# A change to a kernel

A Trainium2 kernel in Tile for eight cores. Each change is traced through the code before it is run; then its result is given, and at the end why.

## The inputs

From the reference program:

~~~python
kernel_name = 'mk_xattn_ffn_d1_seqx_r4_61f9c6'
~~~

The reference program's inputs, by name, type and shape, before any split over the cores:

~~~text
x: bfloat16 [4, 1024, 256]
ctx_1024: bfloat16 [4, 77, 256]
L0_xattn_Wq: bfloat16 [256, 256]
L0_xattn_bq: bfloat16 [256]
L0_xattn_Wk: bfloat16 [256, 256]
L0_xattn_bk: bfloat16 [256]
L0_xattn_Wv: bfloat16 [256, 256]
L0_xattn_bv: bfloat16 [256]
L0_xattn_Wo: bfloat16 [256, 256]
L0_xattn_bo: bfloat16 [256]
L0_ffn_w_fc: bfloat16 [1024, 256]
L0_ffn_b_fc: bfloat16 [1024]
L0_ffn_w_proj: bfloat16 [256, 1024]
L0_ffn_b_proj: bfloat16 [256]
~~~

## The kernel

This version passes the check below.

~~~python
import numpy as np
import ml_dtypes
from concourse import mybir
from concourse.libnrt import PhysicalAddress, get_dma_mask_from_physical, logical_to_physical_core_id
from concourse.kernels.custom_comms.operand import DstId, remote_transfer
DT = mybir.dt
ALU = mybir.AluOpType
ACTF = mybir.ActivationFunctionType
AX = mybir.AxisListType
BF, F16, F32, I32 = DT.bfloat16, DT.float16, DT.float32, DT.int32
GROUPS = [list(range(8))]
NK = 77
GH = [6, 6, 4]
GOFF = [0, 512, 1024]
NT = 11
def tile_info():
    info = []
    for j in range(NT):
        g = min(j // 4, 2)
        c = j * 128 - GOFF[g]
        h0 = sum(GH[:g]) + c // NK
        info.append((g, c, min(h0, 13)))
    return info
INFO = tile_info()
def constants():
    p = np.arange(128)
    cb = np.zeros((128, 6, 160), np.float32)
    cb[p, 0, p] = 1.0
    cb[p, 1, 28 + p % 4] = -1.0
    cb[p, 1, 60 + p % 4] = -1.0
    cb[p, 2, 4 + p // 32] = -1.0
    cb[p, 2, 36 + p // 32] = -1.0
    cb[4, 3, 64] = 1.0
    cb[5, 4, 64] = 1.0
    cb[2, 5, :] = 1.0
    ch = np.zeros((128, 176), np.float32)
    ch[p, p] = 1.0
    for j, (g, c, hb) in enumerate(INFO):
        f = c + p
        head = np.where(f < GH[g] * NK, sum(GH[:g]) + f // NK, -1)
        for i in range(3):
            ch[:, 128 + 3 * j + i] = head == hb + i
    for hl in range(6):
        ch[:96, 161 + hl] = p[:96] // 16 == hl
    kr = np.zeros((32, 1408), np.float32)
    for g in range(3):
        for hl in range(GH[g]):
            kr[sum(GH[:g]) + hl, GOFF[g] + hl * NK:GOFF[g] + (hl + 1) * NK] = 1.0
    cb = cb.astype(ml_dtypes.bfloat16)
    cc = np.concatenate([cb[:, 0, 0:128], ch.astype(np.float16).view(ml_dtypes.bfloat16)], axis=1)
    return cb[:, 1:6], cc, kr.astype(np.float16)
def input_shard_spec():
    eight = ("core_a", "core_b", "hbm")
    return {
        "x": (("core_a", "core_b"), "hbm", None),
        "ctx_1024": (("core_a", "core_b"), None, None),
        "L0_ffn_w_fc": (eight, None),
        "L0_ffn_b_fc": (eight,),
        "L0_ffn_w_proj": (None, eight),
    }
class Event:
    def __init__(self):
        self.time = None
TUNE = {}
class Thread:
    def __init__(self, gen, prio, ready):
        args = {k: v for k, v in gen.gi_frame.f_locals.items() if isinstance(v, (int, str))}
        self.key = gen.__name__ + "".join(" %s=%s" % kv for kv in sorted(args.items()))
        self.picks = 0
        prio += TUNE.get(self.key, 0)
        self.gen, self.prio, self.ready, self.last = gen, prio, ready, None
        self.req, self.value, self.done = None, None, Event()
class Planner:
    HOP = 180
    SAME = 130
    BIAS = 250
    NEAR = 150
    def __init__(self, banks):
        self.free = {e: 0 for e in ("PE", "DVE", "ACT", "POOL", "SP")}
        self.banks = banks
        self.at = [0] * len(banks)
        self.threads = []
        self.idle = None
    def spawn(self, gen, prio=0, ready=0):
        th = Thread(gen, prio, ready)
        self.threads.append(th)
        self.step(th)
        return th.done
    def step(self, th):
        while True:
            try:
                req = th.gen.send(th.value)
            except StopIteration:
                th.done.time = th.ready
                self.threads.remove(th)
                return
            th.value = None
            if req[0] == "pick":
                th.value = TUNE.get("%s#%d" % (th.key, th.picks), req[1])
                th.picks += 1
            elif req[0] == "free":
                self.at[req[1][1]] = th.ready
            elif req[0] == "set":
                req[1].time = th.ready
            elif req[0] == "delay":
                th.ready += req[1]
            elif req[0] == "at":
                th.ready = max(th.ready, req[1])
            elif req[0] == "spawn":
                th.value = [self.spawn(g, req[1], th.ready) for g in req[2]]
            else:
                th.req = req
                return
    def candidate(self, th):
        kind = th.req[0]
        if kind == "wait":
            if any(e.time is None for e in th.req[1:]):
                return None
            return max([th.ready] + [e.time for e in th.req[1:]])
        if kind == "bank":
            times = [t for t in self.at if t is not None]
            return max(th.ready, min(times)) if times else None
        if kind == "any":
            return self.choose(th)[3]
        return self.start(th, kind)
    def choose(self, th):
        only = TUNE.get("%s#%d" % (th.key, th.picks))
        opts = [(self.start(th, e), e, c) for e, c in th.req[1].items() if only in (None, e)]
        return min((t + c + (self.BIAS if e == "DVE" else 0), e, c, t) for t, e, c in opts)
    def start(self, th, eng):
        lat = 0
        if th.last is not None and not (th.last == eng == "PE"):
            lat = self.SAME if th.last == eng else self.HOP
        return max(th.ready + lat, self.free[eng])
    def run(self):
        while self.threads:
            groups = {}
            for th in self.threads:
                t = self.candidate(th)
                if t is not None:
                    kind = th.req[0]
                    if kind == "any":
                        kind = self.choose(th)[1]
                    groups.setdefault(kind, []).append((t, th.prio, th))
            assert groups, "planner stuck"
            kind = min(groups, key=lambda g: min(c[0] for c in groups[g]))
            first = min(c[0] for c in groups[kind])
            t, _, th = min((c for c in groups[kind] if c[0] <= first + self.NEAR), key=lambda c: (c[1], c[0]))
            kind = th.req[0]
            if kind == "wait":
                th.ready, th.last = t, "X"
            elif kind == "bank":
                k = min((v, i) for i, v in enumerate(self.at) if v is not None)[1]
                self.at[k] = None
                th.ready = t
                th.value = (self.banks[k], k)
            else:
                cost = th.req[1]
                if kind == "any":
                    _, kind, cost, t = self.choose(th)
                    th.value = kind
                    th.picks += 1
                if kind == "PE" and self.idle is not None:
                    self.idle(t - self.free[kind])
                th.ready = t + cost
                self.free[kind] = th.ready
                th.last = kind
            self.step(th)
def kernel(tc, ins, outs):
    nc = tc.nc
    cbn, chn, krn = constants()
    cbd = nc.inline_tensor(cbn, name="cbd")
    chd = nc.inline_tensor(chn, name="chd")
    krd = nc.inline_tensor(krn, name="krd")
    with (
        tc.sbuf_pool(name="const", bufs=1) as cp,
        tc.psum_pool(name="banks", bufs=1) as pp,
        tc.manual_schedule(),
    ):
        body(tc, ins, outs[0], cp, pp, cbd, chd, krd)
def PRIO(stage, i=0):
    base = {"norm": -100, "bcol": -95, "Wq": -90, "Wk": -90, "ctx": -85, "query": -80, "key": -70, "max": 0, "exp": 0,
            "maxg": 3, "table": 22, "weights": 15, "Wv": 5, "Wo": 6, "value": 2, "corr": 30, "attend": 1, "ffn": 40}
    step = {"norm": 6, "query": 8, "key": 1}
    return base[stage] + step.get(stage, 10) * i
def body(tc, ins, out, cp, pp, cbd, chd, krd):
    nc = tc.nc
    V, S, P, T, Y = nc.vector, nc.scalar, nc.gpsimd, nc.tensor, nc.sync
    banks = [pp.tile([128, 512], F32, name="bank%d" % i)[:] for i in range(8)]
    pl = Planner(banks[:7])
    ENG = {"DVE": nc.vector, "ACT": nc.scalar, "POOL": nc.gpsimd}
    def copy(e, out_, in_):
        (S.copy if e == "ACT" else ENG[e].tensor_copy)(out_, in_)
    warm = cp.tile([128, 512], BF, name="warm")
    V.memset(warm[:], 0.0)
    def idle(gap):
        for _ in range(int((gap - 150) // 260)):
            T.matmul(banks[7][:, 0:256], warm[:, 0:128], warm[:, 0:256], start=True, stop=True)
    def bc(ap2, k):
        return ap2.unsqueeze(2).to_broadcast([ap2.shape[0], ap2.shape[1], k])
    def vw(bank, dt, n):
        ap = bank[0]
        if dt != F32:
            ap = ap.bitcast(dt)
        return ap[:, 0:n]
    def tile(shape, dt, name):
        return cp.tile(shape, dt, name=name)
    cb = tile([128, 5, 160], BF, "cb")
    cc = tile([128, 304], BF, "cc")
    xt = [tile([128, 2, 256], BF, "xt%d" % h) for h in range(2)]
    ctxn = tile([NK, 256], BF, "ctxn")
    wraw = tile([128, 512], BF, "wraw")
    wnat = {nm: tile([128, 2, 256], BF, "nat" + nm) for nm in ("Wk", "Wq", "Wv", "Wo")}
    browA = tile([128, 288], BF, "browA")
    browB = tile([128, 256], BF, "browB")
    browC = tile([128, 256], BF, "browC")
    bob = tile([128, 256], BF, "bob")
    kb = tile([128, 1408], F16, "kb")
    def wload(eng, nm):
        eng.dma_start(out=wnat[nm][:], in_=ins["L0_xattn_" + nm][:, :].rearrange("(m p) k -> p m k", p=128))
    def bload(eng, br, i, key, n):
        eng.dma_start(out=br[i:i + 1, 0:n], in_=ins[key][:].unsqueeze(0))
    V.memset(browA[:], 0.0)
    V.memset(browB[:], 0.0)
    V.memset(browC[:], 0.0)
    xv = ins["x"][:, :, :].rearrange("b (p t) d -> p (b t) d", t=4)
    Y.dma_start(out=xt[0][:], in_=xv[:, 0:2, :])
    S.dma_start(out=xt[1][:], in_=xv[:, 2:4, :])
    P.dma_start(out=ctxn[:], in_=ins["ctx_1024"][:, :, :].rearrange("b s d -> (b s) d"))
    Y.dma_start(out=cc[:], in_=chd[:, :])
    wload(Y, "Wk")
    wload(Y, "Wq")
    bload(P, browA, 0, "L0_xattn_bk", 256)
    bload(P, browA, 1, "L0_xattn_bq", 256)
    Y.dma_start(out=kb[96:128, :], in_=krd[:, :])
    Y.dma_start(out=wraw[:, 0:256], in_=ins["L0_ffn_w_fc"][:, :])
    Y.dma_start(out=wraw[:, 256:512].rearrange("p (m k) -> p m k", m=2),
                in_=ins["L0_ffn_w_proj"][:, :].rearrange("(m p) k -> p m k", p=128))
    wload(Y, "Wv")
    Y.dma_start(out=cb[:], in_=cbd[:, :, :])
    bload(Y, browB, 2, "L0_xattn_bv", 256)
    Y.dma_start(out=bob[:], in_=ins["L0_xattn_bo"][:].unsqueeze(0).to_broadcast([128, 256]))
    wload(Y, "Wo")
    bload(Y, browC, 5, "L0_ffn_b_fc", 128)
    bload(Y, browC, 4, "L0_ffn_b_proj", 256)
    idb = cc[:, 0:128]
    ch = cc[:, 128:304].bitcast(F16)
    idh = ch[:, 0:128]
    vm = ch[:, 128:161].rearrange("p (j i) -> p j i", i=3)
    mk = ch[0:96, 161:167]
    wqT = tile([128, 2, 3, 128], BF, "wqT")
    V.memset(wqT[:], 0.0)
    sel0 = tile([128, 80], BF, "sel0")
    V.memset(sel0[:], 0.0)
    V.memset(sel0[0:1, :], 1.0)
    bcol = tile([128, 3], F32, "bcol")
    V.memset(bcol[:], 0.0)
    nhalf = tile([128, 4], F32, "nhalf")
    V.memset(nhalf[:], -0.5)
    V.memset(kb[0:96, :], 0.0)
    nmx = tile([128, 4, 128], F16, "nmx")
    V.memset(nmx[:], 0.0)
    nmx = [nmx[:, t, :] for t in range(4)]
    call = tile([128, 8, 128], BF, "call")
    cx = [call[:, t, :] for t in range(4)]
    chid = [call[:, 4 + t, :] for t in range(4)]
    cw = tile([128, 64], BF, "cw")
    for _ in range(7):
        T.matmul(banks[7], warm[:, 0:128], warm[:], start=True, stop=True)
    pl.free.update(PE=3300, DVE=2500, ACT=2700, POOL=2700, SP=7000)
    pl.idle = idle
    ev = {}
    def E(*key):
        return ev.setdefault(key, Event())
    def pow2c(amax, n, c, name, c0=0, width=64):
        e2 = tile([128, n], I32, name)
        yield ("DVE", 78)
        V.tensor_scalar(e2[:], amax.bitcast(I32), 0x7F800000, None, ALU.bitwise_and)
        e = yield ("any", {"DVE": 85, "POOL": 175 + 6.6 * n})
        ENG[e].tensor_scalar(c[:, 0:64].rearrange("p (r b) -> p r b", r=2)[:, :, c0:c0 + n],
                             e2[:].bitcast(F32).unsqueeze(1).to_broadcast([128, 2, n]), 2.0 ** -126, 24.0, ALU.max, ALU.mult)
    xnT = [tile([128, 2, 128], F16, "xnT%d" % t) for t in range(4)]
    qt = tile([128, 3, 512], F16, "qt")
    def norm1(t):
        yield ("at", 2550 + 400 * (t // 2))
        x = xt[t // 2][:, t % 2, :]
        st = tile([128, 6], F32, "l1st%d" % t)
        mv = tile([128, 2], F32, "l1mv%d" % t)
        rs = tile([128, 1], F32, "l1rs%d" % t)
        yield ("DVE", 331)
        V.bn_stats(st[:], x)
        yield ("DVE", 75)
        V.bn_aggr(mv[:], st[:])
        yield ("DVE", 69)
        V.tensor_scalar(rs[:], mv[:, 1:2], 1e-5, None, ALU.add)
        yield ("POOL", 505)
        P.tensor_tensor(rs[:], rs[:], nhalf[:, 0:1], ALU.pow)
        xn = tile([128, 256], F16, "xn%d" % t)
        yield ("DVE", 256)
        V.tensor_scalar(xn[:], x, mv[:, 0:1], rs[:], ALU.subtract, ALU.mult)
        b = yield ("bank",)
        ps = vw(b, F16, 256).rearrange("p (k r) -> p k r", k=2)
        yield ("PE", 130)
        for k in range(2):
            T.transpose(ps[:, k, :], xn[:, k * 128:(k + 1) * 128], idh)
        e = yield ("any", {"ACT": 264, "DVE": 198})
        copy(e, xnT[t][:], ps[:])
        yield ("free", b)
        yield ("set", E("xn", t))
    wT = {}
    def wtrans(nm, at):
        yield ("at", at)
        b = yield ("bank",)
        ps = vw(b, BF, 512).rearrange("p (k n) -> p k n", k=2)
        yield ("PE", 430 if nm in ("Wk", "Wq") else 260)
        for m in range(2):
            for k in range(2):
                T.transpose(ps[:, k, m * 128:(m + 1) * 128], wnat[nm][:, m, k * 128:(k + 1) * 128], idb)
        if nm == "Wq":
            e = yield ("any", {"ACT": 530, "DVE": 410})
            copy(e, wqT[:, :, 0:2, 0:96], ps[:, :, 0:192].rearrange("p k (g c) -> p k g c", g=2))
            copy(e, wqT[:, :, 2, 0:64], ps[:, :, 192:256])
        else:
            w = tile([128, 2, 256], BF, "T" + nm)
            e = yield ("any", {"ACT": 478, "DVE": 335})
            copy(e, w[:], ps[:])
            wT[nm] = w
        yield ("free", b)
        yield ("set", E(nm))
    ctxT = tile([128, 2, 256], BF, "ctxT")
    def ctxtr():
        yield ("at", 3350)
        b = yield ("bank",)
        ps = vw(b, BF, 2 * (NK + 1)).rearrange("p (k n) -> p k n", k=2)
        yield ("PE", 150)
        for k in range(2):
            T.transpose(ps[:, k, 0:NK], ctxn[:, k * 128:(k + 1) * 128], idb[0:NK, 0:NK])
        e = yield ("any", {"DVE": 370, "ACT": 520})
        for k in range(2):
            copy(e, ctxT[:, k, 0:3 * NK].rearrange("p (r n) -> p r n", r=3), ps[:, k, 0:NK].unsqueeze(1).to_broadcast([128, 3, NK]))
        yield ("free", b)
        yield ("set", E("ctx"))
    def bcols():
        yield ("at", 4300)
        b = yield ("bank",)
        ps = vw(b, F32, 18).rearrange("p (g i) -> p g i", g=3)[0:96]
        yield ("PE", 30)
        for g in range(3):
            T.matmul(ps[:, g, :], browA[:, 96 * g:96 * g + 96], idb[:, 0:6], start=True, stop=True)
        yield ("DVE", 70)
        V.tensor_scalar(bcol[0:96, 0:3], ps[:, :, 1], 0.25, None, ALU.mult)
        yield ("free", b)
        yield ("set", E("bcol"))
    def keys(g):
        yield ("at", 4300)
        yield ("wait", E("Wk"), E("ctx"))
        m = GH[g] * 16
        b = yield ("bank",)
        ps = vw(b, F32, NK)
        yield ("PE", 130)
        for k in range(2):
            T.matmul(ps[0:m, :], wT["Wk"][:, k, 96 * g:96 * g + m], ctxT[:, k, 0:NK], start=k == 0, stop=False)
        T.matmul(ps[0:m, :], browA[:, 96 * g:96 * g + m], sel0[:, 0:NK], start=False, stop=True)
        yield ("DVE", 65 + GH[g] * 81)
        V.tensor_tensor(kb[0:m, GOFF[g]:GOFF[g] + GH[g] * NK].rearrange("p (h k) -> p h k", k=NK),
                             ps[0:m, :].unsqueeze(1).to_broadcast([m, GH[g], NK]), bc(mk[0:m, 0:GH[g]], NK), ALU.mult)
        yield ("free", b)
        yield ("set", E("k", g))
    UNITS = [(0, 1), (1, 2), (2, 4)]
    def query(u, g):
        t0, t1 = UNITS[u]
        yield ("wait", E("Wq"), E("bcol"), *[E("xn", t) for t in range(t0, t1)])
        w = 128 * (t1 - t0)
        b = yield ("bank",)
        ps = vw(b, F32, w)
        yield ("PE", 1.05 * w)
        for t in range(t0, t1):
            for k in range(2):
                T.matmul(ps[:, 128 * (t - t0):128 * (t - t0) + 128], wqT[:, k, g, :], xnT[t][:, k, :], start=k == 0, stop=k == 1)
        e = yield ("any", {"ACT": 145 + 0.833 * w, "DVE": 130 + w})
        if e == "ACT":
            S.activation(qt[:, g, 128 * t0:128 * t1], ps, ACTF.Identity, bias=bcol[:, g:g + 1], scale=0.25)
        else:
            V.tensor_scalar(qt[:, g, 128 * t0:128 * t1], ps, 0.25, bcol[:, g:g + 1], ALU.mult, ALU.add)
        yield ("free", b)
        for t in range(t0, t1):
            yield ("set", E("q", t, g))
    def maxima(t):
        yield ("wait", *[E("max", t, g) for g in range(3)])
        b = yield ("bank",)
        ps = vw(b, F16, 128)
        yield ("PE", 60)
        T.transpose(ps, nmx[t], idh)
        e = yield ("any", {"DVE": 265, "ACT": 370})
        copy(e, qt[96:128, :, t * 128:(t + 1) * 128], ps[96:128, :].unsqueeze(1).to_broadcast([32, 3, 128]))
        yield ("free", b)
        yield ("set", E("m", t))
    def maxg(t, g):
        yield ("wait", E("q", t, g), E("k", g))
        n = GH[g] * NK
        b = yield ("bank",)
        ps = vw(b, F32, n)
        yield ("PE", n * 0.52)
        T.matmul(ps, qt[:, g, t * 128:(t + 1) * 128], kb[:, GOFF[g]:GOFF[g] + n], start=True, stop=True)
        yield ("DVE", 65 + n * 1.04)
        V.tensor_reduce(nmx[t][:, 96 + 6 * g:96 + 6 * g + GH[g]], ps.rearrange("p (h k) -> p h k", k=NK), AX.X, ALU.max, negate=True)
        yield ("free", b)
        yield ("set", E("max", t, g))
    pt = tile([128, NT, 512], F16, "pt")
    def exps(t):
        yield ("wait", E("m", t))
        done = yield ("spawn", PRIO("exp", t), [expq(t, j0) for j0 in range(0, NT, 4)])
        yield ("wait", *done)
        yield ("set", E("e", t))
    def expq(t, j0):
        n = min(4, NT - j0)
        b = yield ("bank",)
        ps = b[0].rearrange("p (j r) -> p j r", j=4)
        yield ("PE", 70 * n)
        for j in range(j0, j0 + n):
            T.matmul(ps[:, j - j0, :], kb[:, 128 * j:128 * j + 128], qt[:, INFO[j][0], 128 * t:128 * t + 128], start=True, stop=True)
        yield ("ACT", 50 + 107 * n)
        S.activation(pt[:, j0:j0 + n, 128 * t:128 * t + 128], ps[:, 0:n, :], ACTF.Exp)
        yield ("free", b)
    def table():
        yield ("wait", *[E("e", t) for t in range(4)])
        yield ("ACT", 1400)
        S.activation(warm[0:1, 510:511], warm[0:1, 511:512], ACTF.Gelu)
        yield ("set", E("table"))
    mineF = tile([128, 384], BF, "mineF")
    mineP = tile([128, 256], BF, "mineP")
    everyF = tile([128, 8, 384], BF, "everyF")
    everyP = tile([128, 8, 256], BF, "everyP")
    wr = [tile([128, 256], BF, "wr%d" % i) for i in range(2)]
    def quant(i):
        def b32(ap):
            return ap.rearrange("p (b k) -> p b k", k=32)
        yield ("at", 5300)
        wam = tile([128, 8], F32, "wam%d" % i)
        yield ("DVE", 335)
        V.tensor_reduce(wam[:], b32(wraw[:, 256 * i:256 * i + 256]), AX.X, ALU.max, apply_absolute_value=True)
        yield from pow2c(wam[:], 8, cw, "ew%d" % i, 8 * i)
        wc = cw[:, 8 * i:8 * i + 8]
        wy = tile([128, 256], BF, "wy%d" % i)
        e = yield ("any", {"POOL": 567, "DVE": 335})
        ENG[e].tensor_tensor(b32(wy[:]), b32(wraw[:, 256 * i:256 * i + 256]), bc(wc, 32), ALU.add)
        if i == 0:
            e = yield ("any", {"POOL": 567, "DVE": 335})
            ENG[e].tensor_tensor(b32(wr[0][:]), b32(wy[:]), bc(wc, 32), ALU.subtract)
        else:
            e = yield ("any", {"POOL": 740, "DVE": 400})
            for m in range(2):
                ENG[e].tensor_tensor(wr[1][:, 128 * m:128 * m + 128].rearrange("p (k b) -> p b k", b=4),
                                     b32(wy[:, 128 * m:128 * m + 128]), bc(wc[:, 4 * m:4 * m + 4], 32), ALU.subtract)
        b = yield ("bank",)
        ps = vw(b, BF, 256)
        yield ("PE", 132)
        for m in range(2):
            T.transpose(ps[:, m * 128:(m + 1) * 128], wr[i][:, m * 128:(m + 1) * 128], idb)
        e = yield ("any", {"ACT": 264, "DVE": 198})
        copy(e, (mineP if i else mineF)[:, 0:256], ps)
        yield ("free", b)
    def spread(i, every, mine):
        yield ("wait", E("entered"))
        yield ("POOL", 150)
        cc = group[1]
        cc.remote_dma_broadcast_einops(every[:], mine[:], remote_sem=cc.sems[i], repeat="R P f -> S P R f")
        cc.wait_inc(cc.sems[i], 16, acquire=[every[:]])
    def weightsF():
        yield from quant(0)
        yield ("at", 7800)
        b = yield ("bank",)
        ps = vw(b, F32, 128)
        yield ("PE", 200)
        for k in range(2):
            T.matmul(ps, cb[:, 1, 4 - 4 * k:132 - 4 * k], mineF[:, 128 * k:128 * k + 128], start=k == 0, stop=False)
        T.matmul(ps, cb[:, 3, 0:128], browC[:, 0:128], start=False, stop=True)
        yield ("ACT", 158)
        S.copy(mineF[:, 256:384], ps)
        yield ("DVE", 202)
        V.tensor_tensor(mineF[32:64, 256:384], ps[32:64, :], mineF[32:64, 256:384], ALU.subtract)
        yield ("free", b)
        yield from spread(0, everyF, mineF)
        yield ("set", E("sentF"))
        yield ("delay", 2650)
        yield ("set", E("everyF"))
    def weightsP():
        yield from quant(1)
        yield ("wait", E("sentF"))
        yield from spread(1, everyP, mineP)
        yield ("delay", 500)
        yield ("wait", E("everyF"))
        yield ("delay", 1456)
        yield ("set", E("everyP"))
    vb = tile([128, NT, 3, 17], F16, "vb")
    def values():
        yield ("at", 6000)
        yield ("POOL", 100)
        group.append(tc.collective(replica_groups=GROUPS, shared_outs=[everyF[:], everyP[:]] + [r[:] for r in recv], sems=8))
        group.append(group[0].__enter__())
        yield ("set", E("entered"))
        yield ("POOL", 155)
        P.tensor_copy(vb[:, :, :, 16], vm)
        yield ("POOL", 920)
        P.memset(call[:], 0.0)
        P.memset(call[:, :, 64:65], 1.0)
        yield ("wait", E("Wv"), E("ctx"))
        done = yield ("spawn", PRIO("value"), [value(j0, n) for j0, n in ((0, 6), (6, 5))])
        yield ("wait", *done)
        yield ("set", E("vb"))
    def value(j0, n):
        b = yield ("bank",)
        ps = vw(b, F32, 288).rearrange("p (j i d) -> p j i d", j=6, i=3)
        yield ("PE", 75 * n)
        for j in range(j0, j0 + n):
            g, c, hb = INFO[j]
            for k in range(2):
                T.matmul(ps[:, j - j0, :, :], ctxT[:, k, c % NK:c % NK + 128], wT["Wv"][:, k, hb * 16:hb * 16 + 48], start=k == 0, stop=False)
            T.matmul(ps[:, j - j0, :, :], cb[:, 4, 0:128], browB[:, hb * 16:hb * 16 + 48], start=False, stop=True)
        yield ("DVE", 370)
        V.tensor_tensor(vb[:, j0:j0 + n, :, 0:16].rearrange("p j i d -> p (j i) d"), ps[:, 0:n].rearrange("p j i d -> p (j i) d"),
                        bc(vm[:, j0:j0 + n, :].rearrange("p j i -> p (j i)"), 16), ALU.mult)
        yield ("free", b)
    sp = tile([128, 256], BF, "sp")
    def corr():
        yield ("wait", E("everyP"))
        b = yield ("bank",)
        ps = vw(b, F32, 256)
        for k0 in (0, 2, 4, 6):
            yield ("PE", 263)
            for k in (k0, k0 + 1):
                T.matmul(ps, cb[:, 0, 28 - 4 * k:156 - 4 * k], everyP[:, k, :], start=k == 0, stop=False)
        yield ("PE", 132)
        T.matmul(ps, cb[:, 2, 0:128], browC[:], start=False, stop=True)
        yield ("ACT", 264)
        S.copy(sp[:], ps)
        yield ("DVE", 335)
        V.tensor_tensor(sp[32:64, :], ps[32:64, :], sp[32:64, :], ALU.subtract)
        yield ("free", b)
        yield ("set", E("sp"))
    x1 = [tile([128, 256], F32, "x1%d" % t) for t in range(4)]
    xqT = [tile([128, 3, 128], BF, "xqT%d" % t) for t in range(4)]
    xb = [tile([128, 2, 256], F16, "xb%d" % h) for h in range(2)]
    def resid(hf):
        yield ("at", 7500)
        yield ("POOL", 1105)
        P.tensor_tensor(xb[hf][:], xt[hf][:], bob[:].unsqueeze(1).to_broadcast([128, 2, 256]), ALU.add)
        yield ("set", E("xb", hf))
    def attend(t):
        def wt(shape, dt, nm):
            return tile(shape, dt, "%s%d" % (nm, t))
        yield ("wait", E("e", t), E("vb"), E("Wo"))
        b = yield ("bank",)
        ps = vw(b, F32, 272).rearrange("p (h d) -> p h d", d=17)
        yield ("PE", 300)
        for j in (0, 2, 4, 6, 8, 10, 1, 3, 5, 7, 9):
            hb = INFO[j][2]
            a = 2 if j == NT - 1 else 0
            T.matmul(ps[:, hb + a:hb + 3, :], pt[:, j, t * 128:(t + 1) * 128], vb[:, j, a:3, :],
                     start=j == 0, stop=True, skip_group_check=True)
        rd = wt([128, 16], F32, "rd")
        yield ("DVE", 165)
        V.reciprocal(rd[:], ps[:, :, 16])
        at = wt([128, 16, 16], F16, "at")
        yield ("DVE", 335)
        V.tensor_tensor(at[:], ps[:, :, 0:16], bc(rd[:], 16), ALU.mult)
        yield ("free", b)
        b = yield ("bank",)
        ps2 = vw(b, F16, 256).rearrange("p (k r) -> p k r", k=2)
        yield ("PE", 132)
        for k in range(2):
            T.transpose(ps2[:, k, :], at[:, 8 * k:8 * k + 8, :].rearrange("p h d -> p (h d)"), idh)
        atT = wt([128, 2, 128], F16, "atT")
        e = yield ("any", {"DVE": 198, "ACT": 264})
        copy(e, atT[:], ps2)
        yield ("free", b)
        b = yield ("bank",)
        ps3 = vw(b, F32, 256)
        yield ("wait", E("xb", t // 2))
        yield ("PE", 393)
        T.matmul(ps3, idh, xb[t // 2][:, t % 2, :], start=True, stop=False)
        for k in range(2):
            T.matmul(ps3, atT[:, k, :], wT["Wo"][:, k, :], start=False, stop=k == 1)
        st2 = wt([128, 6], F32, "st2")
        mv2 = wt([128, 2], F32, "mv2")
        rs2 = wt([128, 1], F32, "rs2")
        yield ("DVE", 331)
        V.bn_stats(st2[:], ps3)
        (kept,) = yield ("spawn", PRIO("attend", t), [keep(t, b, ps3)])
        yield ("DVE", 75)
        V.bn_aggr(mv2[:], st2[:])
        yield ("DVE", 69)
        V.tensor_scalar(rs2[:], mv2[:, 1:2], 1e-5, None, ALU.add)
        yield ("POOL", 505)
        P.tensor_tensor(rs2[:], rs2[:], nhalf[:, 0:1], ALU.pow)
        xn2 = wt([128, 256], F32, "xn2")
        nm2 = wt([128, 1], F32, "nm2")
        yield ("wait", kept)
        e = yield ("pick", "DVE" if t < 2 else "ACT")
        if e == "DVE":
            yield ("DVE", 323)
            V.tensor_scalar(xn2[:], x1[t][:], mv2[:, 0:1], rs2[:], ALU.subtract, ALU.mult)
        else:
            yield ("DVE", 130)
            V.tensor_scalar(nm2[:], mv2[:, 0:1], rs2[:], -1.0, ALU.mult, ALU.mult)
            yield ("ACT", 493)
            S.activation(xn2[:], x1[t][:], ACTF.Identity, bias=nm2[:], scale=rs2[:])
        xam = wt([128, 8], F32, "xam")
        yield ("DVE", 335)
        V.tensor_reduce(xam[:], xn2[:].rearrange("p (b k) -> p b k", k=32), AX.X, ALU.max, apply_absolute_value=True)
        yield from pow2c(xam[:], 8, cx[t], "ex%d" % t)
        xy = wt([128, 256], BF, "xy")
        e = yield ("any", {"DVE": 335, "POOL": 567})
        ENG[e].tensor_tensor(xy[:].rearrange("p (b k) -> p b k", k=32), xn2[:].rearrange("p (b k) -> p b k", k=32), bc(cx[t][:, 0:8], 32), ALU.add)
        b = yield ("bank",)
        ps4 = vw(b, BF, 384).rearrange("p (k r) -> p k r", k=3)
        yield ("PE", 198)
        T.transpose(ps4[:, 2, :], cx[t], idb)
        for k in range(2):
            T.transpose(ps4[:, k, :], xy[:, k * 128:(k + 1) * 128], idb)
        e = yield ("any", {"DVE": 265, "ACT": 370})
        copy(e, xqT[t][:], ps4)
        yield ("free", b)
        yield ("set", E("xq", t))
    def keep(t, b, ps3):
        yield ("delay", 150)
        e = yield ("any", {"ACT": 264, "DVE": 335})
        copy(e, x1[t][:], ps3)
        yield ("free", b)
    ov = out[:, :, :].rearrange("b (h p t) d -> p (b h) (t d)", h=2, t=4)
    def ffn(t):
        yield ("wait", E("xq", t), E("everyF"), E("table"))
        h = tile([128, 8, 32, 4], F16, "h%d" % t)
        hq = tile([128, 9, 128], BF, "hq%d" % t)
        hy = tile([128, 8, 32, 4], BF, "hy%d" % t)
        ham = tile([128, 32], F32, "ham%d" % t)
        parts = [(0, 4), (4, 6), (6, 8)] if t == 3 else [(0, 4), (4, 8)]
        yield ("spawn", PRIO("ffn", t), [hidden(t, a, z, parts, h, hq, hy, ham) for a, z in parts])
        yield ("wait", E("hq", t, 0), E("everyP"))
        b = yield ("bank",)
        po = vw(b, F32, 256)
        for a in (0, 4, 6):
            yield ("wait", E("hq", t, a), *([E("sp")] if a == 6 else []))
            n = 4 if a == 0 else 2
            yield ("PE", 131 * (n + (a == 6)))
            for k in range(a, a + n):
                T.matmul(po, hq[:, k, :], everyP[:, k, :], start=k == 0, stop=False)
            if a == 6:
                T.matmul(po, hq[:, 8, :], sp[:], start=False, stop=True)
        outb = tile([128, 256], BF, "outb%d" % t)
        yield ("DVE", 335)
        V.tensor_tensor(outb[:], po, x1[t][:], ALU.add)
        yield ("free", b)
        yield ("POOL", 200)
        sent.append(t)
        deliver(t, outb, len(sent))
        if len(sent) == 4:
            group[0].__exit__(None, None, None)
    recv = [tile([128, 8, 256], BF, "recv%d" % t) for t in range(4)]
    group = []
    sent = []
    def deliver(t, outb, nth):
        cc = group[1]
        parts = [(1, 4), (4, 6), (6, 8)] if nth == 4 else [(1, 8)]
        sems = cc.sems[nth + 1:nth + 1 + len(parts)]
        for arm in tc.SwitchCoreId([mybir.EngineType.Pool, mybir.EngineType.SP], n=256):
            rank = arm.logical % 8
            src = int(arm) % 128
            dst = logical_to_physical_core_id(arm.logical - rank, arm.node_id_4, trn_type="TRN2")
            if rank:
                pa = PhysicalAddress.from_phys(dst, node_id=arm.node_id_4)
                sem = next(m for m, (a, z) in zip(sems, parts) if a <= rank < z)
                cc.remote_dma_fused([remote_transfer(
                    dst_ids=[DstId(rid=pa.rid, pnc=pa.pnc)], dma_engine_mask=get_dma_mask_from_physical(src, dst),
                    remote_sem=sem.sem, src=outb[:], dst=recv[t][:, rank, :])])
            else:
                Y.dma_start(out=ov[:, 0, t * 256:(t + 1) * 256], in_=outb[:])
                for m, (a, z) in zip(sems, parts):
                    members = [logical_to_physical_core_id(arm.logical + r, arm.node_id_4, trn_type="TRN2") for r in range(a, z)]
                    cc.wait_inc(m, sum(bin(get_dma_mask_from_physical(x, src)).count("1") for x in members), acquire=[recv[t][:, a:z, :]])
                    Y.dma_start(out=ov[:, a:z, t * 256:(t + 1) * 256], in_=recv[t][:, a:z, :])
    def hidden(t, a, z, parts, h, hq, hy, ham):
        m = z - a
        w = 128 * m
        c = chid[t]
        b = yield ("bank",)
        ph = vw(b, F32, w)
        yield ("PE", 1.545 * w)
        for k in range(3):
            T.matmul(ph, xqT[t][:, k, :], everyF[:, a:z, k * 128:(k + 1) * 128], start=k == 0, stop=k == 2)
        yield ("ACT", 50 + 0.835 * w)
        S.activation(h[:, a:z].rearrange("p c k b -> p c b k"), ph.rearrange("p (c b k) -> p c b k", b=4, k=32), ACTF.Gelu)
        yield ("free", b)
        yield ("DVE", 65 + 1.05 * w)
        V.tensor_reduce(ham[:, 4 * a:4 * z].rearrange("p (c b) -> p c b", b=4), h[:, a:z].rearrange("p c k b -> p c b k"),
                        AX.X, ALU.max, apply_absolute_value=True)
        yield from pow2c(ham[:, 4 * a:4 * z], 4 * m, c, "eh%d%d" % (t, a), 4 * a)
        yield ("set", E("c", t, a))
        e = yield ("any", {"DVE": 65 + 0.528 * w, "POOL": 125 + 1.915 * w})
        ENG[e].tensor_tensor(hy[:, a:z], h[:, a:z],
                             c[:, 4 * a:4 * z].rearrange("p (c b) -> p c b", b=4).unsqueeze(2).to_broadcast([128, m, 32, 4]), ALU.add)
        if z == 8:
            yield ("wait", *[E("c", t, q[0]) for q in parts])
        yield ("spawn", PRIO("ffn", t), [turn(t, q, min(q + (2 if a else 4), z), hq, hy, c) for q in range(a, z, 2 if a else 4)])
    def turn(t, a, z, hq, hy, c):
        z += z == 8
        w = 128 * (z - a)
        b = yield ("bank",)
        pq = vw(b, BF, w)
        yield ("PE", 0.516 * w)
        for k in range(a, z):
            T.transpose(pq[:, 128 * (k - a):128 * (k - a) + 128], hy[:, k].rearrange("p k b -> p (k b)") if k < 8 else c, idb)
        e = yield ("any", {"ACT": 50 + 0.833 * w, "DVE": 65 + 0.52 * w})
        copy(e, hq[:, a:z, :], pq.rearrange("p (c k) -> p c k", k=128))
        yield ("free", b)
        yield ("set", E("hq", t, a))
    for t in range(4):
        pl.spawn(norm1(t), PRIO("norm", t))
    pl.spawn(ctxtr(), PRIO("ctx"))
    pl.spawn(bcols(), PRIO("bcol"))
    pl.spawn(wtrans("Wk", 3500), PRIO("Wk"))
    pl.spawn(wtrans("Wq", 3900), PRIO("Wq"))
    for g in range(3):
        pl.spawn(keys(g), PRIO("key", g))
    for u in range(len(UNITS)):
        for g in range(3):
            pl.spawn(query(u, g), PRIO("query", u))
    for t in range(4):
        for g in range(3):
            pl.spawn(maxg(t, g), PRIO("maxg", t))
        pl.spawn(maxima(t), PRIO("max", t))
        pl.spawn(exps(t), PRIO("exp", t))
    pl.spawn(table(), PRIO("table"))
    pl.spawn(weightsF(), PRIO("weights"))
    pl.spawn(weightsP(), PRIO("weights", 1))
    pl.spawn(wtrans("Wv", 7000), PRIO("Wv"))
    pl.spawn(wtrans("Wo", 7400), PRIO("Wo"))
    pl.spawn(values(), PRIO("value"))
    for hf in range(2):
        pl.spawn(resid(hf), PRIO("corr", hf))
    pl.spawn(corr(), PRIO("corr"))
    for t in range(4):
        pl.spawn(attend(t), PRIO("attend", t))
        pl.spawn(ffn(t), PRIO("ffn", t))
    pl.run()
~~~

## The check

Each version is built for the chip and then run in the instruction-level simulator with its race detector on. The run must end, and the outputs must be finite and agree with the reference within bounds. A version can fail by a data race, a semaphore race, a deadlock, NaN or inf, wrong values, a read of memory that it has not written, or a refusal by the build. The simulator fills memory that was never written with NaN and refuses most reads of bytes that still belong to an earlier tile. Tile gives a tile its slot at its first write; tiles of one tag take their slots in the order in which the code first writes them, while other ready work may be reordered; a deadlock over slots is found when the kernel is built.

## Change 1, to the kernel above

~~~diff
--- before.py
+++ after.py
@@ -24,15 +24,14 @@
 INFO = tile_info()
 def constants():
     p = np.arange(128)
-    cb = np.zeros((128, 6, 160), np.float32)
+    cb = np.zeros((128, 5, 160), np.float32)
     cb[p, 0, p] = 1.0
-    cb[p, 1, 28 + p % 4] = -1.0
-    cb[p, 1, 60 + p % 4] = -1.0
+    cb[p, 1, p % 4] = -1.0
+    cb[p, 1, 4 + p % 4] = -1.0
     cb[p, 2, 4 + p // 32] = -1.0
     cb[p, 2, 36 + p // 32] = -1.0
-    cb[4, 3, 64] = 1.0
-    cb[5, 4, 64] = 1.0
-    cb[2, 5, :] = 1.0
+    cb[5, 3, 64] = 1.0
+    cb[2, 4, :] = 1.0
     ch = np.zeros((128, 176), np.float32)
     ch[p, p] = 1.0
     for j, (g, c, hb) in enumerate(INFO):
@@ -48,7 +47,7 @@
             kr[sum(GH[:g]) + hl, GOFF[g] + hl * NK:GOFF[g] + (hl + 1) * NK] = 1.0
     cb = cb.astype(ml_dtypes.bfloat16)
     cc = np.concatenate([cb[:, 0, 0:128], ch.astype(np.float16).view(ml_dtypes.bfloat16)], axis=1)
-    return cb[:, 1:6], cc, kr.astype(np.float16)
+    return cb[:, 1:5], cc, kr.astype(np.float16)
 def input_shard_spec():
     eight = ("core_a", "core_b", "hbm")
     return {
@@ -205,7 +204,7 @@
         return ap[:, 0:n]
     def tile(shape, dt, name):
         return cp.tile(shape, dt, name=name)
-    cb = tile([128, 5, 160], BF, "cb")
+    cb = tile([128, 4, 160], BF, "cb")
     cc = tile([128, 304], BF, "cc")
     xt = [tile([128, 2, 256], BF, "xt%d" % h) for h in range(2)]
     ctxn = tile([NK, 256], BF, "ctxn")
@@ -215,6 +214,8 @@
     browB = tile([128, 256], BF, "browB")
     browC = tile([128, 256], BF, "browC")
     bob = tile([128, 256], BF, "bob")
+    sp = tile([128, 256], BF, "sp")
+    nmk = tile([8, 1], F32, "nmk")
     kb = tile([128, 1408], F16, "kb")
     def wload(eng, nm):
         eng.dma_start(out=wnat[nm][:], in_=ins["L0_xattn_" + nm][:, :].rearrange("(m p) k -> p m k", p=128))
@@ -242,7 +243,7 @@
     Y.dma_start(out=bob[:], in_=ins["L0_xattn_bo"][:].unsqueeze(0).to_broadcast([128, 256]))
     wload(Y, "Wo")
     bload(Y, browC, 5, "L0_ffn_b_fc", 128)
-    bload(Y, browC, 4, "L0_ffn_b_proj", 256)
+    bload(Y, sp, 64, "L0_ffn_b_proj", 256)
     idb = cc[:, 0:128]
     ch = cc[:, 128:304].bitcast(F16)
     idh = ch[:, 0:128]
@@ -254,7 +255,9 @@
     V.memset(sel0[:], 0.0)
     V.memset(sel0[0:1, :], 1.0)
     bcol = tile([128, 3], F32, "bcol")
-    V.memset(bcol[:], 0.0)
+    V.memset(sp[:], 0.0)
+    V.memset(nmk[:], -1.0)
+    V.memset(nmk[0:4, :], 0.0)
     nhalf = tile([128, 4], F32, "nhalf")
     V.memset(nhalf[:], -0.5)
     V.memset(kb[0:96, :], 0.0)
@@ -272,13 +275,15 @@
     ev = {}
     def E(*key):
         return ev.setdefault(key, Event())
-    def pow2c(amax, n, c, name, c0=0, width=64):
+    def pow2c(amax, n, out_, name):
         e2 = tile([128, n], I32, name)
         yield ("DVE", 78)
         V.tensor_scalar(e2[:], amax.bitcast(I32), 0x7F800000, None, ALU.bitwise_and)
         e = yield ("any", {"DVE": 85, "POOL": 175 + 6.6 * n})
-        ENG[e].tensor_scalar(c[:, 0:64].rearrange("p (r b) -> p r b", r=2)[:, :, c0:c0 + n],
-                             e2[:].bitcast(F32).unsqueeze(1).to_broadcast([128, 2, n]), 2.0 ** -126, 24.0, ALU.max, ALU.mult)
+        src = e2[:].bitcast(F32).unsqueeze(1).to_broadcast([128, 2, n])
+        if len(out_.shape) == 4:
+            src = e2[:].bitcast(F32).rearrange("p (k b) -> p k b", b=4).unsqueeze(1).to_broadcast([128, 2, n // 4, 4])
+        ENG[e].tensor_scalar(out_, src, 2.0 ** -126, 24.0, ALU.max, ALU.mult)
     xnT = [tile([128, 2, 128], F16, "xnT%d" % t) for t in range(4)]
     qt = tile([128, 3, 512], F16, "qt")
     def norm1(t):
@@ -344,7 +349,7 @@
         yield ("at", 4300)
         b = yield ("bank",)
         ps = vw(b, F32, 18).rearrange("p (g i) -> p g i", g=3)[0:96]
-        yield ("PE", 30)
+        yield ("PE", 120)
         for g in range(3):
             T.matmul(ps[:, g, :], browA[:, 96 * g:96 * g + 96], idb[:, 0:6], start=True, stop=True)
         yield ("DVE", 70)
@@ -439,7 +444,7 @@
         wam = tile([128, 8], F32, "wam%d" % i)
         yield ("DVE", 335)
         V.tensor_reduce(wam[:], b32(wraw[:, 256 * i:256 * i + 256]), AX.X, ALU.max, apply_absolute_value=True)
-        yield from pow2c(wam[:], 8, cw, "ew%d" % i, 8 * i)
+        yield from pow2c(wam[:], 8, cw[:].rearrange("p (r b) -> p r b", r=2)[:, :, 8 * i:8 * i + 8], "ew%d" % i)
         wc = cw[:, 8 * i:8 * i + 8]
         wy = tile([128, 256], BF, "wy%d" % i)
         e = yield ("any", {"POOL": 567, "DVE": 335})
@@ -474,7 +479,7 @@
         yield ("PE", 200)
         for k in range(2):
             T.matmul(ps, cb[:, 1, 4 - 4 * k:132 - 4 * k], mineF[:, 128 * k:128 * k + 128], start=k == 0, stop=False)
-        T.matmul(ps, cb[:, 3, 0:128], browC[:, 0:128], start=False, stop=True)
+        T.matmul(ps, cb[:, 2, 0:128], browC[:, 0:128], start=False, stop=True)
         yield ("ACT", 158)
         S.copy(mineF[:, 256:384], ps)
         yield ("DVE", 202)
@@ -484,10 +489,31 @@
         yield ("set", E("sentF"))
         yield ("delay", 2650)
         yield ("set", E("everyF"))
+    mineS = tile([8, 256], BF, "mineS")
+    def weightsS():
+        b = yield ("bank",)
+        ps = vw(b, F32, 256)[0:8]
+        yield ("PE", 132)
+        T.matmul(ps, cb[:, 0, 0:8], mineP[:], start=True, stop=True)
+        hi = tile([8, 256], BF, "mineH")
+        yield ("ACT", 264)
+        S.copy(hi[:], ps)
+        yield ("DVE", 335)
+        V.scalar_tensor_tensor(mineS[:], hi[:], nmk[:], ps, ALU.mult, ALU.add)
+        yield ("free", b)
+        yield ("POOL", 150)
+        cc = group[1]
+        cc.remote_dma_broadcast_einops(sp[0:64, :], mineS[:], remote_sem=cc.sems[2], repeat="R p f -> S (R p) f")
+        cc.wait_inc(cc.sems[2], 16, acquire=[sp[0:64, :]])
+        yield ("delay", 800)
+        yield ("wait", E("everyP"))
+        yield ("delay", 300)
+        yield ("set", E("sp"))
     def weightsP():
         yield from quant(1)
         yield ("wait", E("sentF"))
         yield from spread(1, everyP, mineP)
+        yield ("spawn", PRIO("weights", 2), [weightsS()])
         yield ("delay", 500)
         yield ("wait", E("everyF"))
         yield ("delay", 1456)
@@ -496,7 +522,7 @@
     def values():
         yield ("at", 6000)
         yield ("POOL", 100)
-        group.append(tc.collective(replica_groups=GROUPS, shared_outs=[everyF[:], everyP[:]] + [r[:] for r in recv], sems=8))
+        group.append(tc.collective(replica_groups=GROUPS, shared_outs=[everyF[:], everyP[:], sp[0:64, :]] + [r[:] for r in recv], sems=9))
         group.append(group[0].__enter__())
         yield ("set", E("entered"))
         yield ("POOL", 155)
@@ -516,28 +542,11 @@
             g, c, hb = INFO[j]
             for k in range(2):
                 T.matmul(ps[:, j - j0, :, :], ctxT[:, k, c % NK:c % NK + 128], wT["Wv"][:, k, hb * 16:hb * 16 + 48], start=k == 0, stop=False)
-            T.matmul(ps[:, j - j0, :, :], cb[:, 4, 0:128], browB[:, hb * 16:hb * 16 + 48], start=False, stop=True)
+            T.matmul(ps[:, j - j0, :, :], cb[:, 3, 0:128], browB[:, hb * 16:hb * 16 + 48], start=False, stop=True)
         yield ("DVE", 370)
         V.tensor_tensor(vb[:, j0:j0 + n, :, 0:16].rearrange("p j i d -> p (j i) d"), ps[:, 0:n].rearrange("p j i d -> p (j i) d"),
                         bc(vm[:, j0:j0 + n, :].rearrange("p j i -> p (j i)"), 16), ALU.mult)
         yield ("free", b)
-    sp = tile([128, 256], BF, "sp")
-    def corr():
-        yield ("wait", E("everyP"))
-        b = yield ("bank",)
-        ps = vw(b, F32, 256)
-        for k0 in (0, 2, 4, 6):
-            yield ("PE", 263)
-            for k in (k0, k0 + 1):
-                T.matmul(ps, cb[:, 0, 28 - 4 * k:156 - 4 * k], everyP[:, k, :], start=k == 0, stop=False)
-        yield ("PE", 132)
-        T.matmul(ps, cb[:, 2, 0:128], browC[:], start=False, stop=True)
-        yield ("ACT", 264)
-        S.copy(sp[:], ps)
-        yield ("DVE", 335)
-        V.tensor_tensor(sp[32:64, :], ps[32:64, :], sp[32:64, :], ALU.subtract)
-        yield ("free", b)
-        yield ("set", E("sp"))
     x1 = [tile([128, 256], F32, "x1%d" % t) for t in range(4)]
     xqT = [tile([128, 3, 128], BF, "xqT%d" % t) for t in range(4)]
     xb = [tile([128, 2, 256], F16, "xb%d" % h) for h in range(2)]
@@ -608,7 +617,7 @@
         xam = wt([128, 8], F32, "xam")
         yield ("DVE", 335)
         V.tensor_reduce(xam[:], xn2[:].rearrange("p (b k) -> p b k", k=32), AX.X, ALU.max, apply_absolute_value=True)
-        yield from pow2c(xam[:], 8, cx[t], "ex%d" % t)
+        yield from pow2c(xam[:], 8, cx[t][:, 0:64].rearrange("p (r b) -> p r b", r=2)[:, :, 0:8], "ex%d" % t)
         xy = wt([128, 256], BF, "xy")
         e = yield ("any", {"DVE": 335, "POOL": 567})
         ENG[e].tensor_tensor(xy[:].rearrange("p (b k) -> p b k", k=32), xn2[:].rearrange("p (b k) -> p b k", k=32), bc(cx[t][:, 0:8], 32), ALU.add)
@@ -662,7 +671,7 @@
     def deliver(t, outb, nth):
         cc = group[1]
         parts = [(1, 4), (4, 6), (6, 8)] if nth == 4 else [(1, 8)]
-        sems = cc.sems[nth + 1:nth + 1 + len(parts)]
+        sems = cc.sems[nth + 2:nth + 2 + len(parts)]
         for arm in tc.SwitchCoreId([mybir.EngineType.Pool, mybir.EngineType.SP], n=256):
             rank = arm.logical % 8
             src = int(arm) % 128
@@ -694,11 +703,12 @@
         yield ("DVE", 65 + 1.05 * w)
         V.tensor_reduce(ham[:, 4 * a:4 * z].rearrange("p (c b) -> p c b", b=4), h[:, a:z].rearrange("p c k b -> p c b k"),
                         AX.X, ALU.max, apply_absolute_value=True)
-        yield from pow2c(ham[:, 4 * a:4 * z], 4 * m, c, "eh%d%d" % (t, a), 4 * a)
+        cv = c[:, 0:64].rearrange("p (k r b) -> p r k b", r=2, b=4)[:, :, a:z, :]
+        yield from pow2c(ham[:, 4 * a:4 * z], 4 * m, cv, "eh%d%d" % (t, a))
         yield ("set", E("c", t, a))
         e = yield ("any", {"DVE": 65 + 0.528 * w, "POOL": 125 + 1.915 * w})
         ENG[e].tensor_tensor(hy[:, a:z], h[:, a:z],
-                             c[:, 4 * a:4 * z].rearrange("p (c b) -> p c b", b=4).unsqueeze(2).to_broadcast([128, m, 32, 4]), ALU.add)
+                             cv[:, 0].unsqueeze(2).to_broadcast([128, m, 32, 4]), ALU.add)
         if z == 8:
             yield ("wait", *[E("c", t, q[0]) for q in parts])
         yield ("spawn", PRIO("ffn", t), [turn(t, q, min(q + (2 if a else 4), z), hq, hy, c) for q in range(a, z, 2 if a else 4)])
@@ -738,7 +748,6 @@
     pl.spawn(values(), PRIO("value"))
     for hf in range(2):
         pl.spawn(resid(hf), PRIO("corr", hf))
-    pl.spawn(corr(), PRIO("corr"))
     for t in range(4):
         pl.spawn(attend(t), PRIO("attend", t))
         pl.spawn(ffn(t), PRIO("ffn", t))
~~~

### Trace

1. Hunks, in order.
 - `constants`: `cb` has 5 planes. Plane 1 carries -1 at columns `p % 4` and `4 + p % 4`, plane 3 is `cb[5,3,64]`, plane 4 is `cb[2,4,:]`. The slice returned is `1:5`.
 - The `cb` tile becomes [128,4,160].
 - New early tiles: `sp` [128,256] BF and `nmk` [8,1] F32.
 - `L0_ffn_b_proj` now loads into `sp` row 64 instead of `browC` row 4.
 - `V.memset(bcol[:], 0.0)` goes. Memsets of `sp`, `nmk` and `nmk[0:4]` come in.
 - `pow2c` takes an output view.
 - `bcols` PE cost changes from 30 to 120 (planner only).
 - `quant` passes a view of `cw`. `weightsF` uses plane 2.
 - New `mineS` and `weightsS`, spawned from `weightsP`, using `sems[2]` and one bank.
 - The collective gains `sp[0:64, :]` and has 9 semaphores.
 - `value` uses plane 3. `corr` and its spawn are removed.
 - `attend` and `hidden` pass views, and `deliver` shifts its semaphores by one.

2. Plane numbers. The tile holds original planes 1..4 as 0..3.
 - Tile plane 1 keeps `4 + p // 32` and `36 + p // 32`, still read as `cb[:, 1, 4 - 4*k:132 - 4*k]`.
 - Tile plane 2 has row 5, column 64, so `cb[:, 2, 0:128]` against `browC[:, 0:128]` moves the fc bias in row 5 to row 64.
 - Tile plane 3 has row 2 all ones, matching `browB` row 2.
 - Tile plane 0 is read only as `cb[:, 0, 0:8]`.
 - All four indices agree.

3. `weightsS` arithmetic. `T.matmul(ps, cb[:, 0, 0:8], mineP[:])` has K=128, M=8, N=256, so 1 KiB of fp32 in one bank. Rows 0-3 and rows 4-7 both hold the four negative sums.
 - `S.copy(hi[:], ps)` rounds them to bf16.
 - `scalar_tensor_tensor(mineS, hi, nmk, ps, mult, add)` has `nmk` = 0 in rows 0-3 and -1 in rows 4-7. It therefore gives `ps` rounded above, and the remainder `ps - hi` below.
 - Only one tensor input is in PSUM, which the Trainium skill's PSUM page allows for VectorE; the SBUF operands all start at partition 0.
 - `mineP` is written by the copy in `quant(1)` before the spawn.

4. Layout of the gathered rows. `repeat="R p f -> S (R p) f"` puts rank k at rows 8k..8k+7 of `sp`, 64 rows in all. On the activation side, `"p (k r b) -> p r k b"` with r=2, b=4 puts chunk k, copy r, block b at column 8k+4r+b.
 - First chunk: columns 0-3 and 4-7. k=3: 24-27 and 28-31. k=7: 56-59 and 60-63.
 - These match rows (k, hi/lo, b) of `sp`.
 - For part (4,6), `cv` is [128,2,2,4], and `src`, with n=8, broadcasts to [128,2,2,4].
 - `cv[:, 0]` is [128,2,4], unsqueezed to [128,2,32,4], matching `hy[:, 4:6]`.
 - The `quant` and `attend` views give the old `[:, :, c0:c0+8]`. The shapes close.

5. Semaphores. `sems[0]`, `sems[1]` and `sems[2]` serve the broadcasts.
 - `deliver` with nth=1 uses 3, nth=2 uses 4, nth=3 uses 5, and nth=4 uses `sems[6:9]`.
 - Highest index 8 of 9. No semaphore is shared by two streams.
 - `sems[2]` is awaited at 16, like the two other broadcasts.

6. Removed `corr` and its waits. The `E("sp")` event was set there; it is now set at the end of `weightsS`, after `E("everyP")`. `ffn` waits for it at `a == 6`, so the planner has a producer and does not stick.

7. Who writes `sp` row 64 last? The line `bload(Y, sp, 64, "L0_ffn_b_proj", 256)` stands in the DMA section. `V.memset(sp[:], 0.0)` stands below it, after `sel0`. Could the memset be meant to run first?
 - The other three bias tiles have `V.memset(browA[:], 0.0)` and its fellows above the DMAs; this one is below.
 - Dependencies follow the written order, so the memset is a write after the DMA's write and waits for it.
 - It then covers rows 0-127, including 64, and nothing writes row 64 again: the broadcast reaches only `sp[0:64, :]`.
 - The output bias is therefore replaced by zero. The column of ones `call[:, :, 64:65]` multiplies a zero row, so finite outputs would miss `b_proj` wherever it is non-zero. That is a wrong-value fault late in the run.

8. Who writes `bcol` now? Its memset was in the same hunk and is removed. The only remaining writer is `V.tensor_scalar(bcol[0:96, 0:3], ps[:, :, 1], 0.25, None, ALU.mult)`. Rows 96-127 have no writer. Does a reader touch them?
 - `query` was not changed. Its PSUM `ps` is `vw(b, F32, w)`, all 128 partitions, and it issues either `S.activation(qt[:, g, ...], ps, Identity, bias=bcol[:, g:g+1], scale=0.25)` or `V.tensor_scalar(..., 0.25, bcol[:, g:g+1], mult, add)`.
 - Both forms take a [128,1] pointer operand, so partitions 96-127 are read on either engine.
 - For u=0, g=0: `wqT` columns 96-127 are zero, so `ps[96:128]` is 0; adding the unwritten bias gives NaN in `qt[96:128, 0, 0:128]`.

9. Could the NaN be overwritten before use? `maxima(t)` does copy into `qt[96:128, ...]`, but it waits on `E("max", t, g)` from `maxg`.
 - `maxg` first runs `T.matmul(ps, qt[:, g, ...], kb[:, GOFF[g]:...])` with all 128 contraction rows.
 - `kb[96:128]` is the loaded `krd` table of ones and zeros, and NaN times either is NaN. Every score of the bank becomes NaN, then `nmx`, then the copied rows of `qt`, then `pt`.
 - `bcol` has its own name in a `bufs=1` pool, so no earlier tile's values stand there; the bytes are the simulator's NaN fill.
 - The fault does not depend on schedule or on which engine `query` picks.

10. The remaining places. `mineS`, `hi` and `nmk` are fully written before their reads. `sp` rows 65-127 are zeroed, and the matching columns of `call` are zeroed too. Space growth is under 2 KiB per partition.

11. Weighing. The unwritten `bcol` rows are met first, in the first `query`, on every schedule. The source is an unwritten read, but `bcol` is a live, partly written tile, and what the simulator sees there is its NaN fill coming out of the activation or `tensor_scalar`. The nearest alternative name is a read of never-written memory. The erased `b_proj` row would only show afterwards. The forecast is a failure by NaN on the way.

Verdict before the run: it produces NaN or inf (chance of passing: 3 in 100).

### Result

The version read memory that it had not written, or went out of bounds.

~~~text
concourse.bass_interp.WorkerFailure: Worker process crashed during simulation: 1 (exit code 1), 2 (exit code 1), 3 (exit code 1), 4 (exit code 1), 5 (exit code 1), 6 (exit code 1), 7 (exit code 1), 8 (exit code 1)
Worker 1 raised RuntimeError: Attempt to read data for sbuf tensor bcol_155 (id: 26) accessed memory that's partially uninitialized
(The other workers' errors are in this exception's `raised`, and on stderr.)
~~~

## Trying a fix

Step 8 found this fault: `bcol_155` in the message is the tile `bcol`, partly uninitialized because rows 96-127 lost their memset, and `query` reads them on all eight workers. The misplaced `sp` memset of step 7 would follow, so it is mended too.

~~~diff
--- before.py
+++ after.py
@@ -225,4 +225,5 @@
     V.memset(browB[:], 0.0)
     V.memset(browC[:], 0.0)
+    V.memset(sp[:], 0.0)
     xv = ins["x"][:, :, :].rearrange("b (p t) d -> p (b t) d", t=4)
     Y.dma_start(out=xt[0][:], in_=xv[:, 0:2, :])
@@ -256,5 +257,5 @@
     V.memset(sel0[0:1, :], 1.0)
     bcol = tile([128, 3], F32, "bcol")
-    V.memset(sp[:], 0.0)
+    V.memset(bcol[:], 0.0)
     V.memset(nmk[:], -1.0)
     V.memset(nmk[0:4, :], 0.0)
~~~

All 128 rows of `bcol` are written before `query` reads them. The memset of `sp` now precedes the load of `L0_ffn_b_proj`, so row 64 keeps the bias, and it still precedes the collective's entry. No tile, semaphore or count is added. The remaining risk lies in the new broadcast of `mineS` into `sp[0:64, :]`, which the first fault kept from running; its layout and its count of 16 agree with the code. Chance of passing: 88 in 100.

The patched version passed the check.

The run confirms that the patched version passes (it was not run on a chip). The patch cures the fault and gives up nothing of the change beyond the memset it restores. The moved `sp` memset had no run of its own, so its part is not proven. Clearing only rows 96 to 127 of `bcol` would also do.

## Why change 1 failed

The rule comes from the message: the simulator refuses a read of a pointer operand, `bcol` here, that takes in unwritten bytes, before any arithmetic, even when most of the operand is written. The message does not name the instruction; the first `query` issued is the likely reader. Before the change the same `query` lines were protected by `V.memset(bcol[:], 0.0)`, which filled all partitions before `bcols` overwrote 96 of them.

A chip would use whatever bytes stood there. They enter `qt[96:128]`, and `maxg` contracts them with the ones in `kb[96:128]`, so each head's maximum is shifted. `maxima` replaces those rows afterwards, and a small finite shift cancels in the softmax. A large value, inf or NaN spoils the result. The code shows this possible harm; no chip run shows it (not run).

The trace in hindsight. The cause was right, in step 8, but the predicted symptom was not.

Step 8's "gives NaN in `qt[96:128, 0, 0:128]`", step 9's "Every score of the bank becomes NaN" and step 11's "its NaN fill coming out of the activation" are false for this run: the simulator refused the read of `bcol` itself, so no NaN was produced. Step 11 named that outcome only as the "nearest alternative".

The failing run did not test step 7's erased `L0_ffn_b_proj` row, because it stopped earlier. By the code that finding stands. The patched version lacks the fault, because its `V.memset(sp[:], 0.0)` now precedes the DMA; its pass does not show what that hunk does alone.

To carry over. When a change deletes a tile's memset, compare the partitions and columns its remaining writers cover with those each reader takes, pointer operands included. Here the checker refused a read of a partly written SBUF tile that took in unwritten partitions, before any NaN could spread.
